# A change to a kernel

A Trainium2 kernel in raw Bass. Each change is traced through the code before it is run; then its result is given, and at the end why.

## The inputs

From the reference program:

~~~python
kernel_name = 'mk_macaron_d1_jaxref_r8_3621d6'
_drawn_inputs = setup_inputs
def setup_inputs(seed: int=0):
    np.random.seed(seed)
    _w = jnp.asarray
    def _L0_attn_setup():
        import jax, jax.numpy as jnp
        import numpy as np
        B, N, DE, H, DH = (2, 128, 128, 16, 64)
        DK = H * DH
        MIN_EXP = -30.0
        EPS = 0.0001
        key = jax.random.key(seed)
        ks = jax.random.split(key, 8)
        def g(i, shape, sc=1.0):
            return jax.random.normal(ks[i], shape, jnp.float32) * sc
        freqs = 10000.0 ** (-np.arange(DH // 2, dtype=np.float64) / (DH // 2))
        omega = jnp.asarray(np.tile(freqs[None, :], (H, 1)), jnp.float32)
        return {'x': g(0, (B, N, DE)), 'Wq': g(1, (DE, 2 * DK), 1.0 / np.sqrt(DE)), 'Wk': g(2, (DE, 2 * DK), 1.0 / np.sqrt(DE)), 'Wv': g(3, (DE, 2 * DK), 1.0 / np.sqrt(DE)), 'Wo': g(4, (2 * DK, DE), 1.0 / np.sqrt(2 * DK)), 'omega': omega, 'mu_raw': g(5, (H,)) - 2.0, 'sigma_raw': g(6, (H,)), 'eta_raw': jnp.ones((H,), jnp.float32), 'gamma_raw': jnp.ones((H,), jnp.float32), 'tau': jnp.ones((H,), jnp.float32), 'nu_raw': jnp.ones((H,), jnp.float32) * 4.0}
    _L0_attn_in = _L0_attn_setup()
    def _L0_ffn_setup():
        import jax, jax.numpy as jnp
        import numpy as np
        B, S, D = (4, 256, 128)
        E, K = (8, 2)
        H = 176
        key = jax.random.key(seed)
        kx, kr, k1, k2, k3 = jax.random.split(key, 5)
        s = 0.02
        return {'x': jax.random.normal(kx, (B, S, D), dtype=jnp.float32), 'w_router': jax.random.normal(kr, (E, D), dtype=jnp.float32) * s, 'w1': jax.random.normal(k1, (E, D, H), dtype=jnp.float32) * s, 'w2': jax.random.normal(k2, (E, H, D), dtype=jnp.float32) * s, 'w3': jax.random.normal(k3, (E, D, H), dtype=jnp.float32) * s}
    _L0_ffn_in = _L0_ffn_setup()
    _d = {'L0_attn_x': _L0_attn_in['x'], 'L0_attn_Wq': _L0_attn_in['Wq'], 'L0_attn_Wk': _L0_attn_in['Wk'], 'L0_attn_Wv': _L0_attn_in['Wv'], 'L0_attn_Wo': _L0_attn_in['Wo'], 'L0_attn_omega': _L0_attn_in['omega'], 'L0_attn_mu_raw': _L0_attn_in['mu_raw'], 'L0_attn_sigma_raw': _L0_attn_in['sigma_raw'], 'L0_attn_eta_raw': _L0_attn_in['eta_raw'], 'L0_attn_gamma_raw': _L0_attn_in['gamma_raw'], 'L0_attn_tau': _L0_attn_in['tau'], 'L0_attn_nu_raw': _L0_attn_in['nu_raw'], 'L0_ffn_w_router': _L0_ffn_in['w_router'], 'L0_ffn_w1': _L0_ffn_in['w1'], 'L0_ffn_w2': _L0_ffn_in['w2'], 'L0_ffn_w3': _L0_ffn_in['w3']}
    _x0 = _d['L0_attn_x']
    _d['L0_attn_x'] = jax.random.normal(jax.random.fold_in(jax.random.key(seed), 1), (8, 512, 128), dtype=_x0.dtype)
    del _x0
    return _d
def setup_inputs(seed=0):
    import zlib
    import numpy as np
    out = dict(_drawn_inputs(seed))
    spreads = {'L0_attn_eta_raw': (1.0, 0.6),
     'L0_attn_gamma_raw': (1.0, 0.6),
     'L0_attn_tau': (1.0, 0.2),
     'L0_attn_nu_raw': (4.0, 0.6)}
    factors = {'L0_ffn_w_router': 8.0, 'L0_ffn_w1': 8.0, 'L0_ffn_w2': 8.0, 'L0_ffn_w3': 8.0}
    for name, (base, spread) in spreads.items():
        noise = np.random.default_rng([zlib.crc32(name.encode()), seed]).standard_normal(out[name].shape)
        drawn = base * np.exp(spread * noise) if base else spread * noise
        out[name] = jnp.asarray(drawn.astype(out[name].dtype))
    for name, factor in factors.items():
        out[name] = (out[name] * factor).astype(out[name].dtype)
    return out
~~~

## The kernel

This version passes the check below. Parts that the changes do not touch are left out, as marked.

~~~python
from contextlib import ExitStack
import numpy as np
import concourse.bass as bass
from concourse import mybir
F32 = mybir.dt.float32
F32R = mybir.dt.float32r
ALU = mybir.AluOpType
ACT = mybir.ActivationFunctionType
AX = mybir.AxisListType
P = 128
D = 128
B, N = 8, 512
TILES = N // P
TT = B * TILES
H, DH = 16, 64
NE, FH = 8, 176
HC = NE * FH // P
LN_EPS = 1e-5
# ... lines 19 to 22 left out
HIGHEST = 3.0e38
OFF = {0: 0, 2: 128, 3: 512, 1: 1024}
ORDER = (0, 2, 3, 1)
SW = 1280
# ... lines 27 to 37 left out
def mm3(pe, out, lhs, rhs, start, stop):
    pe.matmul(out, lhs[1], rhs[0], start=start, stop=False)
    pe.matmul(out, lhs[0], rhs[1], start=False, stop=False)
    return pe.matmul(out, lhs[0], rhs[0], start=False, stop=stop)
# ... lines 42 to 58 left out
        self.out = out
def dense_phase(nc, s, layer):
    first, last_phase = layer == 0, layer == 1
# ... lines 62 to 81 stand in the diff
            "y_slot", "y_out", "y_turned", "x_done", "stored"))
        var_done, ln_done, root_done, rstd_done, dve = (sem(n) for n in (
            "var_done", "ln_done", "root_done", "rstd_done", "dve"))
        xn_dve, xn_act, xt_done, xhi_done, xlo_done = (sem(n) for n in (
            "xn_dve", "xn_act", "xt_done", "xhi_done", "xlo_done"))
        logit_done, gap_done, exp_done, w_done, wexp_dve, wexp_act, wb_done = (sem(n) for n in (
            "logit_done", "gap_done", "exp_done", "w_done", "wexp_dve", "wexp_act", "wb_done"))
        if first:
# ... lines 90 to 97 left out
            stats = sb("stats", [P, TT, 6])
# ... lines 99 to 105 left out
            head_sem, wr_in, ident_in, w13_in, w2_in, angle_in, cst_in, wvo_in = (sem(n) for n in (
                "head_sem", "wr_in", "ident_in", "w13_in", "w2_in", "angle_in", "cst_in", "wvo_in"))
            sm_e, sm_ln, wr_hi, wr_lo, w13_hi, w13_lo, w2_hi, w2_lo = (sem(n) for n in (
                "sm_e", "sm_ln", "wr_hi", "wr_lo", "w13_hi", "w13_lo", "w2_hi", "w2_lo"))
            wv_t, wv_sb, wp_mm, wp_hi, wp_lo = (sem(n) for n in ("wv_t", "wv_sb", "wp_mm", "wp_hi", "wp_lo"))
            ang_done, turns_done, wrap_done, abs_done, cos_done, sin_done, trig_out = (sem(n) for n in (
                "ang_done", "turns_done", "wrap_done", "abs_done", "cos_done", "sin_done", "trig_out"))
            stats_raw = sem("stats_raw")
# ... lines 114 to 119 stand in the diff
        COPY, TURN, ADD, STATS, AGGR = range(1, 6)
        GROUPS = ((0, 2), (2, 5), (5, 8))
# ... lines 122 to 124 left out
        EXP_AT = (None, 14, 47)
        EXPAND_AT = {b: (b - 1) * HC + 8 for b in range(2, B)}
        SPREAD_AT = {b: (b - 1) * HC + 9 for b in range(1, B)}
        REFINED = {1: 2, 2: 3, 5: 4, 7: 5}
        AGAIN_AT = {0: 51, 1: 53, 2: 62, 3: 76, 4: 82, 5: 84} if first else {}
        VALUE_AT = (24, 34, 56, 67) if first else ()
        PIECES = ((0, 2), (2, 5), (5, HC))
# ... lines 132 to 136 left out
        def scratch(g):
            bank = w_bank[(1, 0, 1)[g]]
            n = (GROUPS[g][1] - GROUPS[g][0]) * TILES
            part = lambda lo: bank[:, lo * GT * NE:lo * GT * NE + n * NE].rearrange("p (t e) -> p t e", e=NE)
            return bank[:, 0:n * 2 * NE].rearrange("p (t a e) -> p t a e", a=2, e=NE), part(2), part(3), part(4)
        def at(table, e):
# ... lines 143 to 148 left out
        def tiles(b0, b1):
            return slice(b0 * TILES, b1 * TILES)
# ... lines 151 to 154 left out
        def _(sp):
# ... lines 156 to 204 left out
        def _(pe):
            def turn_x(j, bank):
                pe.wait_ge(xn_act, j + 1)
                if j < 2:
                    pe.wait_ge(xn_dve, j + 1)
                else:
                    pe.wait_ge(xlo_done, j)
                for q in range(TILES):
                    last = pe.transpose(bank[:, q * P:(q + 1) * P], xn[:, j % 2, q], s.ident[:])
                last.then_inc(xt_done, 1)
            def route(b):
# ... lines 216 to 220 left out
                for q in range(TILES):
                    toks = slice((b * TILES + q) * P, (b * TILES + q + 1) * P)
# ... lines 223 to 226 left out
                last.then_inc(logit_done, 1)
            def spread(b):
                if b == 0:
                    pe.wait_ge(wexp_dve, 1)
# ... lines 231 to 237 stand in the diff
                                        wexp[:, b % 2, q].rearrange("p e j -> p (e j)"), s.ident[:])
                last.then_inc(wb_done, 1)
            def products(e):
                c, k, par = e // HC, e % HC, e % 2
                hid_cols = slice(k * P, (k + 1) * P)
                up_cols = slice((HC + k) * P, (HC + k + 1) * P)
                toks = slice(c * N, (c + 1) * N)
                xT = (s.xT[0][:, toks], s.xT[1][:, toks])
# ... lines 246 to 268 left out
            def value_turn(g):
                pe.wait_ge(wvo_in, 32)
                pe.wait_ge(hid_done, VALUE_AT[g] // HC * HC)
# ... lines 272 to 274 left out
            def value_product(g):
                pe.wait_ge(wv_sb, g + 1)
                for k in range(4):
                    last = pe.matmul(value_bank(g)[:, k * P:(k + 1) * P], wvT[:, k * P:(k + 1) * P], wo_raw[:, g * 4 + k],
                                     start=True, stop=True)
# ... lines 280 to 294 stand in the diff
                if b is not None:
                    wait(pe, x_done, e // HC)
                    turn_x(b, turn_bank(b, e))
                b = at(AGAIN_AT, e)
                if b is not None:
                    wait(pe, x_done, e // HC)
# ... lines 301 to 331 left out
        def _(a):
            def do_silu(e):
                par = e % 2
                a.wait_ge(guw_done, e + 1)
                wait(a, gated_done, e - 1)
                a.activation(silu[:, par], g_bank[par], ACT.Silu).then_inc(silu_done, 1)
# ... lines 338 to 341 left out
            def root(n, b0, b1):
                nc.scalar.preload_act_table_set("natural_log_exp_and_others")
                a.wait_ge(var_done, n + 1)
                a.activation(root_y[:, tiles(b0, b1)], var[:, tiles(b0, b1)], ACT.Ln).then_inc(ln_done, 1)
                a.wait_ge(ln_done, n + 1)
                a.activation(root_y[:, tiles(b0, b1)], root_y[:, tiles(b0, b1)], ACT.Exp,
                             scale=-0.5).then_inc(root_done, 1)
            def normalise(j, q0, q1):
                b = j % B
                if q0 == 0:
                    wait(a, xt_done, j - 1)
                for q in range(q0, q1):
                    t = b * TILES + q
                    last = a.activation(xn[:, j % 2, q], s.x_sb[:, t, :], ACT.Identity,
                                        bias=shift[:, t:t + 1], scale=rstd[:, t:t + 1])
                if q1 == TILES:
                    last.then_inc(xn_act, 1)
            def high(j, bank):
                b = j % B
                a.wait_ge(xt_done, j + 1)
                a.activation(s.xT[0][:, b * N:(b + 1) * N], bank, ACT.Copy).then_inc(xhi_done, 1)
            def exponentials(g):
                n = (GROUPS[g][1] - GROUPS[g][0]) * TILES
                a.wait_ge(gap_done, g + 1)
                a.activation(e_s[:, 0:n], gap[:, 0:n], ACT.Exp).then_inc(exp_done, 1)
# ... lines 367 to 371 left out
            def weights_high(n):
                cols = slice(PIECES[n][0] * P, PIECES[n][1] * P)
                a.activation(s.w13[0][:].rearrange("p (a c) -> p a c", a=2)[:, :, cols], w13_raw[:, :, cols],
                             ACT.Copy).then_inc(w13_hi, 1)
            def down_high(n):
                cols = slice(PIECES2[n][0] * P, PIECES2[n][1] * P)
# ... lines 378 to 390 left out
            if first:
                nc.scalar.preload_act_table_set("natural_log_exp_and_others")
                a.wait_ge(sm_e, 1)
                a.activation(sc[:, 0, 0:H], head_in[:, 0], ACT.Exp, scale=-1.0).then_inc(sm_ln, 1)
                a.activation(sc[:, 2], sc[:, 1], ACT.Exp, scale=-1.0).then_inc(sm_ln, 1)
                a.wait_ge(sm_e, 2)
                a.activation(sc[:, 4], sc[:, 3], ACT.Ln).then_inc(sm_ln, 1)
                a.wait_ge(sm_e, 3)
                a.activation(sc[:, 10, 0:H], sc[:, 8, 3 * H:4 * H], ACT.Ln).then_inc(sm_ln, 1)
# ... lines 400 to 419 stand in the diff
            expand(1)
            for e in range(SLOTS):
                c, k, par = e // HC, e % HC, e % 2
# ... lines 423 to 426 left out
                a.activation(hid_hi[:, par], hid[:, par], ACT.Copy).then_inc(hi_done, 1)
# ... lines 428 to 433 left out
                if b is not None:
                    high(B + b, turn_bank(b, e))
                b = at(EXPAND_AT, e)
                if b is not None:
                    expand(b)
# ... lines 439 to 445 stand in the diff
                    root(4, 3, 6)
# ... lines 447 to 454 stand in the diff
                        normalise(j0 + b, TILES // 2, TILES)
                if first and e == 83:
                    a.wait_ge(s.S["w_in"], 16)
                    a.activation(s.wqk0[0], s.wqk_raw, ACT.Copy).then_inc(s.S["w_hi"], 1)
# ... lines 459 to 486 left out
        def _(g):
            def weights_low(n):
                cols = slice(PIECES[n][0] * P, PIECES[n][1] * P)
# ... lines 490 to 511 left out
        def _(v):
            count = [0]
            def step(ins):
                count[0] += 1
                ins.then_inc(dve, 1)
                v.wait_ge(dve, count[0])
# ... lines 518 to 528 left out
            def variance(b0, b1):
                ts(var[:, tiles(b0, b1)], s.mv[:, tiles(b0, b1), 1], LN_EPS, None, ALU.add).then_inc(var_done, 1)
# ... lines 531 to 542 left out
            def normalise(j, q0, q1):
                b = j % B
                for q in range(q0, q1):
                    t = b * TILES + q
                    last = ts(xn[:, j % 2, q], s.x_sb[:, t, :], s.mv[:, t, 0:1], rstd[:, t:t + 1],
                              ALU.subtract, ALU.mult)
                last.then_inc(xn_dve, 1)
            def low(j, bank):
                b = j % B
                cols = slice(b * N, (b + 1) * N)
                v.wait_ge(xhi_done, j + 1)
                tt(s.xT[1][:, cols], bank, s.xT[0][:, cols].bitcast(F32), ALU.subtract).then_inc(xlo_done, 1)
            wide = lambda x, n: x.unsqueeze(2).broadcast_to([P, n, NE])
            flat = lambda x: x.rearrange("p t e -> p (t e)")
            def size(g):
                return (GROUPS[g][1] - GROUPS[g][0]) * TILES
            def route_gap(g):
                n = size(g)
                both, logits, _, _ = scratch(g)
                v.wait_ge(logit_done, GROUPS[g][1])
                step(v.tensor_copy(second[:, 0:n], both[:, :, 1]))
                step(tt(logits, both[:, :, 0], second[:, 0:n], ALU.add))
                step(v.tensor_reduce(sm[:, 0, 0:n], logits, AX.X, ALU.max))
                tt(gap[:, 0:n], logits, wide(sm[:, 0, 0:n], n), ALU.subtract).then_inc(gap_done, 1)
            def prio(n):
                return s.prio[:].unsqueeze(1).broadcast_to([P, n, NE])
            def prefer(pick, k, n, out):
                step(tt(pick, pick, prio(n), ALU.mult))
                step(v.tensor_reduce(sm[:, k, 0:n], pick, AX.X, ALU.max))
                step(tt(out, pick, wide(sm[:, k, 0:n], n), ALU.is_equal))
            def route_first(g):
                n = size(g)
                _, logits, pick, _ = scratch(g)
                step(tt(pick, logits, wide(sm[:, 0, 0:n], n), ALU.is_equal))
            def route_rest(g):
                n = size(g)
                _, _, pick, rest = scratch(g)
                v.wait_ge(gap_done, g + 1)
                step(stt(rest, pick, -HIGHEST, gap[:, 0:n], ALU.mult, ALU.add))
            def route_second(g):
                n = size(g)
                _, _, _, rest = scratch(g)
                step(v.tensor_reduce(sm[:, 0, 0:n], rest, AX.X, ALU.max))
                step(tt(rest, rest, wide(sm[:, 0, 0:n], n), ALU.is_equal))
            def route_both(g):
                n = size(g)
                _, _, pick, rest = scratch(g)
                step(tt(pick, pick, second[:, 0:n], ALU.add))
            def route_weights(g):
                n = size(g)
                _, _, pick, _ = scratch(g)
                v.wait_ge(exp_done, g + 1)
                step(v.tensor_reduce(sm[:, 1, 0:n], e_s[:, 0:n], AX.X, ALU.add))
                step(v.reciprocal(sm[:, 2, 0:n], sm[:, 1, 0:n]))
                step(tt(pick, pick, wide(sm[:, 2, 0:n], n), ALU.mult))
                tt(w[:, tiles(*GROUPS[g])], pick, e_s[:, 0:n], ALU.mult).then_inc(w_done, 1)
# ... lines 599 to 602 left out
            def weigh(e):
                c, k, par = e // HC, e % HC, e % 2
                if k == 0:
                    v.wait_ge(wb_done, c + 1)
                v.wait_ge(gated_done, e + 1)
                wait(v, lo_done, e - 1)
                tt(hid[:, par], w_bank[c % 2], gated[:, par], ALU.mult).then_inc(hid_done, 1)
# ... lines 610 to 690 left out
            if first:
# ... lines 692 to 697 left out
                aggregate(0, 2)
                variance(0, 2)
# ... lines 700 to 723 stand in the diff
                moments(3)
            for e in range(SLOTS):
                c, k = e // HC, e % HC
                weigh(e)
# ... lines 728 to 737 left out
                for g in (1, 2):
# ... lines 739 to 744 left out
                    if e == ROUTE_AT[g] + 3:
                        route_rest(g)
                        route_second(g)
                    if e == ROUTE_AT[g] + 4:
                        prefer(scratch(g)[3], 2, size(g), second[:, 0:size(g)])
                        route_both(g)
# ... lines 751 to 756 stand in the diff
                    moments(4)
                if e == 1:
                    aggregate(4, 5)
                    variance(2, 5)
# ... lines 761 to 826 left out
def attention_phase(nc, s):
    PAIRS = H * B
    with ExitStack() as ctx:
        sb = lambda name, shape, dt=F32: ctx.enter_context(nc.sbuf_tensor(name, shape, dt))
        sem = lambda name: ctx.enter_context(nc.semaphore(name))
# ... lines 832 to 847 left out
        stats = sb("stats_at", [P, TILES, 6])
        S = s.S
# ... lines 850 to 856 left out
        late_xn = (val_odd[6], val_odd[7])
        scratch = s.p7[:, N - 4 * TILES:N - 2 * TILES], s.p7[:, N - 2 * TILES:N]
# ... lines 859 to 862 left out
        def live(i, r):
            return not isinstance(i, int) or 0 <= i * 16 + r < PAIRS
        def parity(r):
            return (r // B) % 2
# ... lines 867 to 872 stand in the diff
            if isinstance(i, int) and not 0 < i * 2 + r // B + 1 < H:
                return None
            return r // B + 1
        @block.sync
        def _(sp):
# ... lines 878 to 901 left out
        def _(pe):
            def scores(i, r):
                n = i * 16 + r
                wait(pe, S["rot_done"], n + 1)
                wait(pe, S["trc_done"], n - 1)
# ... lines 907 to 910 left out
            def norms(i, r):
                n = i * 16 + r
# ... lines 913 to 918 stand in the diff
                for I in range(TILES):
                    last = pe.matmul(s.p5[:, I:I + 1], squares[:, I * P:(I + 1) * P], s.ones[:, 0:1],
                                     start=True, stop=True)
                last.then_inc(S["q2_done"], 1)
            def project(i, r):
# ... lines 924 to 930 left out
                toks = slice(b * N, (b + 1) * N)
# ... lines 932 to 943 left out
            def values(i, r):
                b = r % B
                if live(i, r + 1):
                    wait(pe, S["qn_done"], i * 16 + r + 2)
                    wait(pe, S["norm_done"], i * 16 + r + 2)
# ... lines 949 to 953 left out
            def turn_x(j):
                pe.wait_ge(S["late_xn"], j + 1)
                wait(pe, S["late_lo"], j)
# ... lines 957 to 962 stand in the diff
                    pe.wait_ge(S["late_lo"], 2)
                wait(pe, S["trc_done"], n + 1)
# ... lines 965 to 968 left out
                for I in range(TILES):
                    for J in range(I + 1):
                        last = pe.matmul(s.p7[:, I * P:(I + 1) * P], turned[:, OFF[I] + J * P:OFF[I] + (J + 1) * P],
# ... lines 972 to 991 stand in the diff
            def build(part, i, off):
                h, par = i * 2 + off, off % 2
                if part == EXP:
                    a.wait_ge(S["w_in"], h * 16 + 16)
                    wait(a, S["qk_done"], (h - 1) * B)
                    a.activation(wqk[par][0][:], wqk_raw[:], ACT.Copy).then_inc(S["w_hi"], 1)
                    a.wait_ge(S["arg_done"], h + 1)
                    a.activation(decay[par][:], decay[par][:], ACT.Exp).then_inc(S["decay_done"], 1)
                elif part == LN:
# ... lines 1001 to 1004 left out
                    a.activation(lam[par][:], decay2[:], ACT.Ln, bias=hp[par][:, A_PLUS_B:A_PLUS_B + 1],
                                 scale=hp[par][:, NEG_A:NEG_A + 1]).then_inc(S["lnv_done"], 1)
# ... lines 1007 to 1014 left out
            def key_norms(i, r):
# ... lines 1016 to 1018 left out
                a.activation(knorm[:], s.p6[:], ACT.Identity,
                             bias=hp[par][:, NEG_NU_A:NEG_NU_A + 1]).then_inc(S["norm_done"], 1)
# ... lines 1021 to 1049 left out
            def late_root():
                a.wait_ge(S["late_var"], 1)
                a.activation(s.late_root, s.late_var, ACT.Ln).then_inc(S["late_ln"], 1)
                a.wait_ge(S["late_ln"], 1)
                a.activation(s.late_root, s.late_root, ACT.Exp, scale=-0.5).then_inc(S["late_root"], 1)
            def late_normalise(j):
                a.wait_ge(S["late_rstd"], 1)
                for q in range(TILES):
                    k = j * TILES + q
                    last = a.activation(late_xn[j][:, q * P:(q + 1) * P], s.x_sb[:, 6 * TILES + k, :], ACT.Identity,
                                        bias=s.late_shift[:, k:k + 1], scale=s.late_rstd[:, k:k + 1])
                last.then_inc(S["late_xn"], 1)
# ... lines 1062 to 1072 stand in the diff
                    late_normalise(0)
                    late_normalise(1)
                if live(i, r):
# ... lines 1076 to 1082 left out
                for part in (EXP, LN):
                    if building(part, i, r):
                        build(part, i, building(part, i, r))
                if live(i, r + 2):
                    square(i, r + 2)
                if live(i, r) and parity(r) == 0:
# ... lines 1089 to 1094 stand in the diff
            def build(i, off):
                h, par = i * 2 + off, off % 2
                g.wait_ge(S["lnv_done"], h + 1)
                apart(g, S["pool_passed"])
                g.tensor_scalar(lam[par][:], lam[par][:], hp[par][:, LAM_SCALE:LAM_SCALE + 1],
                                hp[par][:, NEG_LN_NU:NEG_LN_NU + 1], ALU.mult, ALU.add).then_inc(S["lam0_done"], 1)
            def rotate(i, r):
                n = i * 16 + r
                wait(g, S["cos_done"], n + 1)
                wait(g, S["crossed_in"], 32 * (n + 1))
                wait(g, S["s_done"], n)
                g.tensor_tensor(rot[:], by_cos[:], crossed[:], ALU.add).then_inc(S["rot_done"], 1)
            def spread(i, r):
                n, par = i * 16 + r, parity(r)
                wait(g, S["decay_done"], i * 2 + r // B + 1)
                wait(g, S["norm_done"], n + 1)
                wait(g, S["w_done"], n)
                for I in ORDER:
                    last = g.tensor_tensor(ek[:, span(I)], decay[par][:, span(I)], knorm[:, 0:(I + 1) * P], ALU.mult)
                last.then_inc(S["ek_done"], 1)
# ... lines 1115 to 1124 left out
        def _(v):
# ... lines 1126 to 1160 left out
                v.scalar_tensor_tensor(s.pS[:, 0:SW], s.pS[:, 0:SW], -2.0, ek[:], ALU.mult, ALU.add).then_inc(S["w_done"], 1)
# ... lines 1162 to 1173 left out
            def accumulate(i, r):
                n, b = i * 16 + r, r % B
                v.wait_ge(S["av_done"], n + 1)
                v.wait_ge(S["rinv_done"], n + 1)
                for I in range(TILES):
                    xt = s.x_sb[:, b * TILES + I, :]
                    last = v.scalar_tensor_tensor(xt, s.p7[:, I * P:(I + 1) * P], rinv[:, r % 4, I:I + 1], xt,
                                                  ALU.mult, ALU.add)
                last.then_inc(S["acc_done"], 1)
            def moments(r, n):
                b = r % B
                v.wait_ge(S["acc_done"], n + 1)
                for I in range(TILES):
                    last = v.bn_stats(stats[:, I, :], s.x_sb[:, b * TILES + I, :])
# ... lines 1188 to 1194 stand in the diff
                wait(v, trig_in[par], (i + r // 16) * 128 + 128)
                wait(v, S["crossed_in"], 32 * n)
                v.tensor_tensor(two(by_sin[:]), two(s.pQK[:]), both(sin[par]), ALU.mult).then_inc(S["bs_done"], 1)
                wait(v, S["rot_done"], n)
                v.tensor_tensor(two(by_cos[:]), two(s.pQK[:]), both(cos[par]), ALU.mult).then_inc(S["cos_done"], 1)
            def late_moments():
                for I in range(TILES):
                    last = v.bn_stats(stats[:, I, :], s.x_sb[:, 7 * TILES + I, :])
                last.then_inc(S["late_stat"], 1)
# ... lines 1204 to 1208 left out
                v.tensor_scalar(s.late_var, s.mv[:, LATE, 1], LN_EPS, None, ALU.add).then_inc(S["late_var"], 1)
            def late_refine():
                t, mean = scratch
                v.wait_ge(S["late_root"], 1)
                v.tensor_copy(t, s.late_root).then_inc(S["late_step"], 1)
                v.wait_ge(S["late_step"], 1)
                v.tensor_tensor(t, t, s.late_root, ALU.mult).then_inc(S["late_step"], 1)
                v.wait_ge(S["late_step"], 2)
                v.tensor_tensor(t, t, s.late_var, ALU.mult).then_inc(S["late_step"], 1)
                v.wait_ge(S["late_step"], 3)
                v.tensor_scalar(t, t, -0.5, 1.5, ALU.mult, ALU.add).then_inc(S["late_step"], 1)
                v.wait_ge(S["late_step"], 4)
                v.tensor_tensor(s.late_rstd, t, s.late_root, ALU.mult).then_inc(S["late_step"], 1)
                v.tensor_scalar(mean, s.mv[:, LATE, 0], -1.0, None, ALU.mult).then_inc(S["late_step"], 1)
                v.wait_ge(S["late_step"], 6)
                v.tensor_tensor(s.late_shift, mean, s.late_rstd, ALU.mult).then_inc(S["late_rstd"], 1)
            def late_low(j):
                cols = slice((6 + j) * N, (7 + j) * N)
# ... lines 1227 to 1242 stand in the diff
                if live(i, r + 2):
                    turn_parts(i, r + 2)
                if live(i, r - 1):
# ... lines 1246 to 1253 left out
                    late_moments()
                if i == 0 and r == 0:
# ... lines 1256 to 1261 stand in the diff
        sb = lambda name, shape, dt=F32: ctx.enter_context(nc.sbuf_tensor(name, shape, dt))
        ps = lambda name, shape: ctx.enter_context(nc.psum_tensor(name, shape, F32))
        s = Shared(args, out)
        s.trig_d = nc.dram_tensor("trig_d", [3, H, DH // 2, N], F32, kind="Internal").ap()
        s.x_sb = sb("x_sb", [P, TT, D])
        s.xT = [sb(f"xT_{h}", [P, B * N], F32R) for h in ("hi", "lo")]
        s.mv = sb("mv", [P, TT, 2])
        s.w13 = [sb(f"w13_{h}", [P, 2 * HC * P], F32R) for h in ("hi", "lo")]
        s.w2s = [sb(f"w2_{h}", [P, HC * P], F32R) for h in ("hi", "lo")]
        s.wr = sb("wr", [P, 2 * NE], F32R)
        s.wp = [sb(f"wp_{h}", [P, H * P], F32R) for h in ("hi", "lo")]
        s.params = sb("params", [P, H, NPAR])
        s.ident = sb("ident", [P, P])
# ... lines 1275 to 1277 left out
        s.prio = sb("prio", [P, NE])
        s.pS = ps("pS", [P, 3 * N])
        s.pQK = ps("pQK", [P, 2 * N])
        s.pV = ps("pV", [P, 2 * N])
        s.p5, s.p6, s.p7 = s.pV[:, 0:N], s.pV[:, N:2 * N], ps("p7", [P, N])
        s.early = sb("early", [P, 3 * HC * P + 16 * N])
        at = [0]
        def part(n):
            at[0] += n
            return s.early[:, at[0] - n:at[0]]
# ... lines 1288 to 1291 left out
        s.late_var, s.late_root, s.late_rstd, s.late_shift = (part(2 * TILES) for _ in range(4))
        at[0] = 3 * HC * P
        s.by_sin, s.by_cos, s.crossed, s.squares, s.rot = (part(2 * N) for _ in range(5))
        s.u, s.z, s.knorm = part(SW), part(SW), part(N)
        names = ("w_in trig_in0 trig_in1 w_hi w_lo hp_done arg_done decay_done decay2_done lnv_done lam0_done "
# ... lines 1297 to 1304 stand in the diff
def kernel(**inputs):
    import concourse.bacc as bacc
# ... lines 1307 to 1341 left out
~~~

## The check

Each version is built for the chip and then run in the instruction-level simulator with its race detector on. The run must end, and the outputs must be finite and agree with the reference within bounds. A version can fail by a data race, a semaphore race, a deadlock, NaN or inf, wrong values, a read of memory that it has not written, or a refusal by the build. The simulator fills memory that was never written with NaN and refuses most reads of bytes that still belong to an earlier tile.

## Change 1, to the kernel above

~~~diff
--- before.py
+++ after.py
@@ -62,20 +62,25 @@
     tag = f"_d{layer}"
     with ExitStack() as ctx:
         sb = lambda name, shape, dt=F32: ctx.enter_context(nc.sbuf_tensor(name + tag, shape, dt))
-        sem = lambda name: ctx.enter_context(nc.semaphore(name + tag))
-        silu = sb("silu", [P, 2, N])
+        sem = lambda name: s.D1[name] if last_phase and name in s.D1 else ctx.enter_context(nc.semaphore(name + tag))
+        silu = s.silu1 if last_phase else sb("silu", [P, 2, N])
         gated = sb("gated", [P, 2, N])
         hid = sb("hid", [P, 2, N])
         hid_hi = sb("hid_hi", [P, 2, N], F32R)
         hid_lo = sb("hid_lo", [P, 2, N], F32R)
         yT = sb("yT", [P, N])
-        wexp = sb("wexp", [P, 2, TILES, NE, P // NE])
-        xn = sb("xn", [P, 2, TILES, P])
-        var, root_y, rstd, shift = (sb(n, [P, TT]) for n in ("var", "root_y", "rstd", "shift"))
         GT = 3 * TILES
-        sm = sb("sm", [P, 4, GT])
-        gap, e_s, second = (sb(n, [P, GT, NE]) for n in ("gap", "e_s", "second"))
-        w = sb("w", [P, TT, NE])
+        if last_phase:
+            wexp, xn, w, sm = s.wexp1, s.xn1, s.w1_, s.sm1
+            var, root_y, rstd, shift = s.var1, s.root1, s.rstd1, s.shift1
+            gap, e_s, second = s.gap1, s.e_s1, s.second1
+        else:
+            wexp = sb("wexp", [P, 2, TILES, NE, P // NE])
+            xn = sb("xn", [P, 2, TILES, P])
+            var, root_y, rstd, shift = (sb(n, [P, TT]) for n in ("var", "root_y", "rstd", "shift"))
+            sm = sb("sm", [P, 4, GT])
+            gap, e_s, second = (sb(n, [P, GT, NE]) for n in ("gap", "e_s", "second"))
+            w = sb("w", [P, TT, NE])
         guw_done, silu_done, gated_done, hid_done, hi_done, lo_done = (sem(n) for n in (
             "guw_done", "silu_done", "gated_done", "hid_done", "hi_done", "lo_done"))
         y_slot, y_out, y_turned, x_done, stored = (sem(n) for n in (
@@ -114,6 +119,8 @@
             x_in = [sem(f"x_in{q}") for q in range(4)]
         g_bank = (s.pS[:, 0:N], s.pQK[:, 0:N])
         u_bank = (s.pS[:, N:2 * N], s.pQK[:, N:2 * N])
+        if last_phase:
+            g_bank, u_bank = g_bank[::-1], u_bank[::-1]
         y_bank = (s.p6[:], s.p7[:])
         w_bank = (s.p5[:], s.pS[:, 2 * N:3 * N])
         SLOTS = B * HC
@@ -231,7 +238,7 @@
                 else:
                     pe.wait_ge(wexp_act, b)
                     wait(pe, hid_done, (b - 1) * HC)
-                if first and b in REFINED:
+                if b in REFINED and (first or b < 3):
                     pe.wait_ge(rstd_done, REFINED[b])
                 for q in range(TILES):
                     last = pe.transpose(w_bank[b % 2][:, q * P:(q + 1) * P],
@@ -280,15 +287,14 @@
                 last.then_inc(wp_mm, 1)
             if first:
                 pe.wait_ge(ident_in, 16)
-            turn_x(0, y_bank[0])
-            turn_x(1, y_bank[1])
-            if first:
+                turn_x(0, y_bank[0])
+                turn_x(1, y_bank[1])
                 pe.wait_ge(wr_lo, 1)
-            route(0)
-            route(1)
-            products(0)
-            products(1)
-            spread(0)
+                route(0)
+                route(1)
+                products(0)
+                products(1)
+                spread(0)
             for e in range(SLOTS):
                 c, k = e // HC, e % HC
                 b = at(TURN_AT, e)
@@ -400,20 +406,16 @@
                 a.wait_ge(wr_in, 32)
                 a.activation(s.wr[:, 0:NE], wr_raw[:], ACT.Copy).then_inc(wr_hi, 1)
                 root(0, 0, 2)
-            else:
-                root(0, 0, B)
-            a.wait_ge(rstd_done, 1)
-            normalise(0, TILES // 2, TILES)
-            normalise(1, TILES // 2, TILES)
-            high(0, y_bank[0])
-            high(1, y_bank[1])
-            if first:
+                a.wait_ge(rstd_done, 1)
+                normalise(0, TILES // 2, TILES)
+                normalise(1, TILES // 2, TILES)
+                high(0, y_bank[0])
+                high(1, y_bank[1])
                 a.wait_ge(w13_in, 32)
                 for n in range(len(PIECES)):
                     weights_high(n)
-            exponentials(0)
-            do_silu(0)
-            if first:
+                exponentials(0)
+                do_silu(0)
                 a.wait_ge(w2_in, 16)
                 for n in range(len(PIECES2)):
                     down_high(n)
@@ -439,7 +441,7 @@
                 if first and e == 2:
                     root(1, 2, 5)
                 if e in EXP_AT:
-                    if first:
+                    if first or e == EXP_AT[1]:
                         root(EXP_AT.index(e) + 1, *((5, B), (0, 3))[EXP_AT.index(e) - 1])
                     exponentials(EXP_AT.index(e))
                 if first and e == 72:
@@ -447,8 +449,7 @@
                 for j0, table in ((0, TURN_AT), (B, AGAIN_AT)):
                     b = at(table, e + 2)
                     if b is not None:
-                        if first:
-                            a.wait_ge(rstd_done, (2 if b < 5 else 3) if j0 == 0 else 4 + b // 3)
+                        a.wait_ge(rstd_done, (2 if b < 5 else 3) if j0 == 0 else 4 + b // 3)
                         normalise(j0 + b, 0, TILES // 2)
                     b = at(table, e + 1)
                     if b is not None:
@@ -700,24 +701,21 @@
                 v.wait_ge(wr_hi, 1)
                 tt(s.wr[:, NE:2 * NE], wr_raw[:], s.wr[:, 0:NE].bitcast(F32), ALU.subtract).then_inc(wr_lo, 1)
                 refine(0, 0, 2, w_bank[0])
-            else:
-                variance(0, B)
-                refine(0, 0, B, w_bank[0])
-            v.wait_ge(rstd_done, 1)
-            normalise(0, 0, TILES // 2)
-            normalise(1, 0, TILES // 2)
-            low(0, y_bank[0])
-            low(1, y_bank[1])
-            route_gap(0)
-            route_first(0)
-            prefer(scratch(0)[2], 1, size(0), scratch(0)[2])
-            route_rest(0)
-            route_second(0)
-            prefer(scratch(0)[3], 2, size(0), second[:, 0:size(0)])
-            route_both(0)
-            route_weights(0)
-            v.wait_ge(w_done, 1)
-            v.tensor_copy(wexp[:, 0], w[:, tiles(0, 1)].unsqueeze(3).broadcast_to([P, TILES, NE, P // NE])).then_inc(wexp_dve, 1)
+                v.wait_ge(rstd_done, 1)
+                normalise(0, 0, TILES // 2)
+                normalise(1, 0, TILES // 2)
+                low(0, y_bank[0])
+                low(1, y_bank[1])
+                route_gap(0)
+                route_first(0)
+                prefer(scratch(0)[2], 1, size(0), scratch(0)[2])
+                route_rest(0)
+                route_second(0)
+                prefer(scratch(0)[3], 2, size(0), second[:, 0:size(0)])
+                route_both(0)
+                route_weights(0)
+                v.wait_ge(w_done, 1)
+                v.tensor_copy(wexp[:, 0], w[:, tiles(0, 1)].unsqueeze(3).broadcast_to([P, TILES, NE, P // NE])).then_inc(wexp_dve, 1)
             gate(0)
             if first:
                 moments(2)
@@ -751,6 +749,12 @@
                     if e == ROUTE_AT[g] + 5:
                         route_weights(g)
                 if not first:
+                    if e == 1:
+                        refine(1, 2, 5, w_bank[1])
+                    if e == 10:
+                        variance(5, B)
+                    if e == 19:
+                        refine(2, 5, B, w_bank[0])
                     continue
                 if e == 0:
                     aggregate(2, 4)
@@ -867,6 +871,13 @@
         def values_made(i, r):
             return i * B + (r // 16) * B + (r % B + 1 if parity(r) == 0 else B)
         FRONT, EXP, LN, LAM, MASK = 1, 2, 3, 4, 5
+        D = s.D1
+        head_x = (s.pQK[:, 0:N], s.pQK[:, N:2 * N])
+        pair = slice(0, 2 * TILES)
+        choice = s.p6.rearrange("p (k t e) -> p k t e", k=8, e=NE)
+        both_logits = s.p6[:, 0:4 * TILES * NE].rearrange("p (t a e) -> p t a e", a=2, e=NE)
+        logits, pick, rest = choice[:, 2], choice[:, 3], choice[:, 4]
+        wide = lambda x: x.unsqueeze(2).broadcast_to([P, 2 * TILES, NE])
         def building(part, i, r):
             if r % B != part:
                 return None
@@ -913,6 +924,8 @@
                 wait(pe, S["sq_done"], n + 1)
                 wait(pe, S["norm_done"], n)
                 wait(pe, S["qn_done"], n)
+                if n == PAIRS - 1:
+                    pe.wait_ge(D["rstd_done"], 1)
                 if live(i, r - 2) and parity(r - 2) == 0:
                     wait(pe, S["val_done"], values_made(i, r - 2))
                 pe.matmul(s.p6[:], s.ones[:], squares[:, N:2 * N], start=True, stop=True).then_inc(S["kn_done"], 1)
@@ -957,6 +970,41 @@
                 for q in range(TILES):
                     last = pe.transpose(s.p7[:, q * P:(q + 1) * P], late_xn[j][:, q * P:(q + 1) * P], s.ident[:])
                 last.then_inc(S["late_xt"], 1)
+            def head_turn(j):
+                pe.wait_ge(D["xn_act"], j + 1)
+                pe.wait_ge(S["sq_done"], PAIRS)
+                pe.wait_ge(S["cos_done"], PAIRS)
+                for q in range(TILES):
+                    last = pe.transpose(head_x[j][:, q * P:(q + 1) * P], s.xn1[:, j, q], s.ident[:])
+                last.then_inc(D["xt_done"], 1)
+            def head_route(b):
+                pe.wait_ge(D["xlo_done"], b + 1)
+                pe.wait_ge(S["norm_done"], PAIRS)
+                for q in range(TILES):
+                    t = b * TILES + q
+                    toks = slice(t * P, (t + 1) * P)
+                    pe.matmul(both_logits[:, t].rearrange("p a e -> p (a e)"), s.xT[0][:, toks], s.wr[:],
+                              start=True, stop=False)
+                    last = pe.matmul(both_logits[:, t, 0], s.xT[1][:, toks], s.wr[:, 0:NE], start=False, stop=True)
+                last.then_inc(D["logit_done"], 1)
+            def head_products(bank):
+                pe.wait_ge(D["xlo_done"], 2)
+                xT = (s.xT[0][:, 0:N], s.xT[1][:, 0:N])
+                for j, cols in enumerate((slice(0, P), slice(HC * P, (HC + 1) * P))):
+                    last = mm3(pe, bank[:, j * N:(j + 1) * N], tuple(h[:, cols] for h in s.w13), xT, True, True)
+                last.then_inc(D["guw_done"], 1)
+            def head_products_next(bank):
+                pe.wait_ge(S["trc_done"], PAIRS)
+                xT = (s.xT[0][:, 0:N], s.xT[1][:, 0:N])
+                for j, cols in enumerate((slice(P, 2 * P), slice((HC + 1) * P, (HC + 2) * P))):
+                    last = mm3(pe, bank[:, j * N:(j + 1) * N], tuple(h[:, cols] for h in s.w13), xT, True, True)
+                last.then_inc(D["guw_done"], 1)
+            def head_spread():
+                pe.wait_ge(D["wexp_dve"], 1)
+                for q in range(TILES):
+                    last = pe.transpose(s.p5[:, q * P:(q + 1) * P],
+                                        s.wexp1[:, 0, q].rearrange("p e j -> p (e j)"), s.ident[:])
+                last.then_inc(D["wb_done"], 1)
             def weigh(i, r):
                 n = i * 16 + r
                 if n == 0:
@@ -972,20 +1020,35 @@
                                          val[:, J * P:(J + 1) * P], start=(J == 0), stop=(J == I))
                 last.then_inc(S["av_done"], 1)
             def a_step(i, r):
+                n = i * 16 + r
                 if live(i, r):
                     scores(i, r)
+                if n == PAIRS - 1:
+                    head_route(0)
+                    head_route(1)
                 if live(i, r + 1):
                     norms(i, r + 1)
                 if live(i, r + 2):
                     project(i, r + 2)
                 if i == 0 and r in (0, 1):
                     turn_x(r)
+                if n == PAIRS - 2:
+                    head_turn(0)
+                if n == PAIRS:
+                    weigh(i, r - 2)
                 if live(i, r - 1):
                     turn(i, r - 1)
+                if n == PAIRS - 2:
+                    head_turn(1)
                 if live(i, r) and parity(r) == 0:
                     values(i, r)
-                if live(i, r - 2):
+                if n == PAIRS:
+                    head_products(s.pQK)
+                elif live(i, r - 2):
                     weigh(i, r - 2)
+                if n == PAIRS + 1:
+                    head_spread()
+                    head_products_next(s.pS)
             steps(nc.tensor, a_step)
         @block.scalar
         def _(a):
@@ -1062,11 +1125,36 @@
             def late_high(j):
                 a.wait_ge(S["late_xt"], j + 1)
                 a.activation(s.xT[0][:, (6 + j) * N:(7 + j) * N], s.p7[:], ACT.Copy).then_inc(S["late_hi"], 1)
+            def head_root(n, b0, b1):
+                at_ = slice(b0 * TILES, b1 * TILES)
+                a.wait_ge(D["var_done"], n + 1)
+                a.activation(s.root1[:, at_], s.var1[:, at_], ACT.Ln).then_inc(D["ln_done"], 1)
+                a.wait_ge(D["ln_done"], n + 1)
+                a.activation(s.root1[:, at_], s.root1[:, at_], ACT.Exp, scale=-0.5).then_inc(D["root_done"], 1)
+            def head_normalise(j):
+                a.wait_ge(D["rstd_done"], 1)
+                for q in range(TILES):
+                    t = j * TILES + q
+                    last = a.activation(s.xn1[:, j, q], s.x_sb[:, t, :], ACT.Identity,
+                                        bias=s.shift1[:, t:t + 1], scale=s.rstd1[:, t:t + 1])
+                last.then_inc(D["xn_act"], 1)
+            def head_high(j):
+                a.wait_ge(D["xt_done"], j + 1)
+                a.activation(s.xT[0][:, j * N:(j + 1) * N], head_x[j], ACT.Copy).then_inc(D["xhi_done"], 1)
             def a_step(i, r):
+                n = i * 16 + r
                 if live(i, r - 1):
                     soften(i, r - 1)
+                if n == PAIRS - 3:
+                    head_root(0, 0, 2)
+                if n == PAIRS:
+                    a.wait_ge(D["gap_done"], 1)
+                    a.activation(s.e_s1[:, pair], s.gap1[:, pair], ACT.Exp).then_inc(D["exp_done"], 1)
+                    head_root(1, 2, 5)
                 if live(i, r + 1):
                     key_norms(i, r + 1)
+                if n == PAIRS - 2:
+                    head_normalise(1)
                 if i == 0 and r == -1:
                     build(LN, 0, 0)
                 if i == 0 and r == 0:
@@ -1089,6 +1177,15 @@
                     values_out(i, r)
                 if i == 0 and r == -1:
                     late_root()
+                if n == PAIRS - 3:
+                    head_normalise(0)
+                if n == PAIRS - 2:
+                    head_high(0)
+                    head_high(1)
+                if n == PAIRS:
+                    nc.scalar.preload_act_table_set("silu_and_others")
+                    a.wait_ge(D["guw_done"], 1)
+                    a.activation(s.silu1[:, 0], s.pQK[:, 0:N], ACT.Silu).then_inc(D["silu_done"], 1)
             steps(nc.scalar, a_step)
         @block.gpsimd
         def _(g):
@@ -1188,7 +1285,8 @@
                 last.then_inc(S["stat_done"], 1)
                 v.wait_ge(S["stat_done"], n + 1 - (H - 1) * B)
                 for I in range(TILES):
-                    v.bn_aggr(s.mv[:, b * TILES + I, :], stats[:, I, :])
+                    last = v.bn_aggr(s.mv[:, b * TILES + I, :], stats[:, I, :])
+                last.then_inc(S["mv_done"], 1)
             def turn_parts(i, r):
                 n, par = i * 16 + r, parity(r)
                 wait(v, S["qk_done"], n + 1)
@@ -1227,16 +1325,78 @@
                 v.wait_ge(S["late_hi"], j + 1)
                 v.tensor_tensor(s.xT[1][:, cols], s.p7[:], s.xT[0][:, cols].bitcast(F32),
                                 ALU.subtract).then_inc(S["late_lo"], 1)
+            def head_variance(b0, b1):
+                at_ = slice(b0 * TILES, b1 * TILES)
+                v.wait_ge(S["mv_done"], b1)
+                v.tensor_scalar(s.var1[:, at_], s.mv[:, at_, 1], LN_EPS, None, ALU.add).then_inc(D["var_done"], 1)
+            steps_done = [0]
+            def step(ins):
+                steps_done[0] += 1
+                ins.then_inc(D["head_step"], 1)
+                v.wait_ge(D["head_step"], steps_done[0])
+            def head_refine():
+                t, mean = s.p5[:, N - 4 * TILES:N - 2 * TILES], s.p5[:, N - 2 * TILES:N]
+                v.wait_ge(D["root_done"], 1)
+                step(v.tensor_copy(t, s.root1[:, pair]))
+                step(v.tensor_tensor(t, t, s.root1[:, pair], ALU.mult))
+                step(v.tensor_tensor(t, t, s.var1[:, pair], ALU.mult))
+                step(v.tensor_scalar(t, t, -0.5, 1.5, ALU.mult, ALU.add))
+                step(v.tensor_tensor(s.rstd1[:, pair], t, s.root1[:, pair], ALU.mult))
+                step(v.tensor_scalar(mean, s.mv[:, pair, 0], -1.0, None, ALU.mult))
+                v.tensor_tensor(s.shift1[:, pair], mean, s.rstd1[:, pair], ALU.mult).then_inc(D["rstd_done"], 1)
+            def head_low(j):
+                cols = slice(j * N, (j + 1) * N)
+                v.wait_ge(D["xhi_done"], j + 1)
+                v.tensor_tensor(s.xT[1][:, cols], head_x[j], s.xT[0][:, cols].bitcast(F32),
+                                ALU.subtract).then_inc(D["xlo_done"], 1)
+            prio = s.prio[:].unsqueeze(1).broadcast_to([P, 2 * TILES, NE])
+            top = s.sm1[:, 0:3, pair]
+            def head_gap():
+                v.wait_ge(D["logit_done"], 2)
+                step(v.tensor_copy(s.second1[:, pair], both_logits[:, :, 1]))
+                step(v.tensor_tensor(logits, both_logits[:, :, 0], s.second1[:, pair], ALU.add))
+                step(v.tensor_reduce(top[:, 0], logits, AX.X, ALU.max))
+                v.tensor_tensor(s.gap1[:, pair], logits, wide(top[:, 0]), ALU.subtract).then_inc(D["gap_done"], 1)
+            def head_first():
+                step(v.tensor_tensor(pick, logits, wide(top[:, 0]), ALU.is_equal))
+                step(v.tensor_tensor(pick, pick, prio, ALU.mult))
+                step(v.tensor_reduce(top[:, 1], pick, AX.X, ALU.max))
+                step(v.tensor_tensor(pick, pick, wide(top[:, 1]), ALU.is_equal))
+                v.wait_ge(D["gap_done"], 1)
+                step(v.scalar_tensor_tensor(rest, pick, -HIGHEST, s.gap1[:, pair], ALU.mult, ALU.add))
+            def head_second():
+                step(v.tensor_reduce(top[:, 0], rest, AX.X, ALU.max))
+                step(v.tensor_tensor(rest, rest, wide(top[:, 0]), ALU.is_equal))
+                step(v.tensor_tensor(rest, rest, prio, ALU.mult))
+                step(v.tensor_reduce(top[:, 2], rest, AX.X, ALU.max))
+                step(v.tensor_tensor(s.second1[:, pair], rest, wide(top[:, 2]), ALU.is_equal))
+                step(v.tensor_tensor(pick, pick, s.second1[:, pair], ALU.add))
+            def head_weights():
+                v.wait_ge(D["exp_done"], 1)
+                step(v.tensor_reduce(top[:, 1], s.e_s1[:, pair], AX.X, ALU.add))
+                step(v.reciprocal(top[:, 2], top[:, 1]))
+                step(v.tensor_tensor(pick, pick, wide(top[:, 2]), ALU.mult))
+                v.tensor_tensor(s.w1_[:, pair], pick, s.e_s1[:, pair], ALU.mult).then_inc(D["w_done"], 1)
+                v.wait_ge(D["w_done"], 1)
+                v.wait_ge(S["rot_done"], PAIRS)
+                v.tensor_copy(s.wexp1[:, 0], s.w1_[:, 0:TILES].unsqueeze(3).broadcast_to(
+                    [P, TILES, NE, P // NE])).then_inc(D["wexp_dve"], 1)
             def a_step(i, r):
                 if i == 0 and r == 0:
                     late_refine()
+                n = i * 16 + r
+                if n == PAIRS:
+                    accumulate(i, r - 3)
                 if live(i, r - 1):
                     peaks(i, r - 1)
+                if n == PAIRS - 1:
+                    head_low(0)
+                    head_low(1)
                 if live(i, r):
                     distances(i, r)
                 if live(i, r + 1):
                     query_norms(i, r + 1)
-                if live(i, r - 3):
+                if live(i, r - 3) and n != PAIRS:
                     accumulate(i, r - 3)
                 if isinstance(i, int) and (H - 1) * B <= i * 16 + r - 3 < PAIRS:
                     moments(r - 3, i * 16 + r - 3)
@@ -1256,6 +1416,17 @@
                     build_back(0, 0)
                 if i == 0 and r in (0, 1):
                     late_low(r)
+                if n == PAIRS - 4:
+                    head_variance(0, 2)
+                if n == PAIRS - 3:
+                    head_refine()
+                if n == PAIRS - 1:
+                    head_variance(2, 5)
+                    head_gap()
+                    head_first()
+                if n == PAIRS:
+                    head_second()
+                    head_weights()
             steps(nc.vector, a_step)
 def program(nc, args, out):
     with ExitStack() as ctx:
@@ -1297,8 +1468,22 @@
                  "lam_done qk_done bs_done crossed_in cos_done sq_done rot_done norm_done q2_done qn_done kn_done "
                  "ek_done s_done w_done t_done relu_done ln_done zred_done exp_done v_done "
                  "val_done tr_done trc_done av_done rinv_done acc_done stat_done dve_passed pool_passed sp_passed "
-                 "late_stat late_mv late_var late_ln late_root late_rstd late_step late_xn late_xt late_hi late_lo")
+                 "late_stat late_mv late_var late_ln late_root late_rstd late_step late_xn late_xt late_hi late_lo mv_done")
         s.S = {n: ctx.enter_context(nc.semaphore(n)) for n in names.split()}
+        names = ("guw_done silu_done var_done ln_done root_done rstd_done xn_act xt_done xhi_done xlo_done "
+                 "logit_done gap_done exp_done w_done wexp_dve wb_done head_step")
+        s.D1 = {n: ctx.enter_context(nc.semaphore(n + "_d1")) for n in names.split()}
+        at[0] = 0
+        s.xn1 = part(2 * N).rearrange("p (j q t) -> p j q t", j=2, q=TILES)
+        at[0] = SW
+        s.var1, s.root1, s.rstd1, s.shift1 = (part(TT) for _ in range(4))
+        s.sm1 = part(4 * 3 * TILES).rearrange("p (k t) -> p k t", k=4)
+        s.gap1, s.e_s1, s.second1 = (part(3 * TILES * NE).rearrange("p (t e) -> p t e", e=NE) for _ in range(3))
+        s.w1_ = part(TT * NE).rearrange("p (t e) -> p t e", e=NE)
+        at[0] = 3 * HC * P + 2 * N
+        s.wexp1 = part(2 * N).rearrange("p (a t e j) -> p a t e j", a=2, t=TILES, e=NE)
+        at[0] = 3 * HC * P + 10 * N
+        s.silu1 = part(2 * N).rearrange("p (a t) -> p a t", a=2)
         dense_phase(nc, s, 0)
         attention_phase(nc, s)
         dense_phase(nc, s, 1)
~~~

### Trace

1. Hunks in order.
   - `dense_phase` names: for `last_phase`, semaphores come from `s.D1`, and `silu`, `wexp`, `xn`, `w`, `sm`, `var` and others become slices of `s.early`.
   - `g_bank`, `u_bank` are reversed in the last phase.
   - `spread` waits on `rstd_done` for b = 1, 2 in the last phase.
   - PE, ACT and DVE prologues become first-only.
   - ACT `root` at e = 14 in both phases; the `rstd_done` wait before `normalise` is now unconditional.
   - DVE gains refine(1) at e=1, variance(5,B) at 10, refine(2) at 19.
   - Attention: new names on `s.p6`, `s.pQK`, a `rstd_done` wait in `norms`, PE head functions, moved `weigh`, ACT head functions, `mv_done`, DVE head functions, moved `accumulate`.
   - `program`: `mv_done`, `s.D1`, and slices at 0, SW=1280, 5248 and 9344.

2. Loop numbers. PAIRS = 128 and n = 16i+r. Does `n == PAIRS` misfire with a symbolic i? The printed `i == 0 and r == 0` guards would misfire likewise and emit `late_refine` inside the loop, so in the version that passes either i is never symbolic or a symbolic comparison is false. The `steps` function itself is left out.

3. Variance chain. `moments(r - 3, ...)` starts at pair 120, so DVE steps 123 and 124 make `mv_done` 1 and 2. `head_variance(0, 2)` closes step 124 and waits `mv_done` 2. ACT step 125 `head_root(0)` gets `var_done` 1. DVE step 125 `head_refine` gets `root_done` 1 and makes `rstd_done` 1. ACT ends step 125 with `head_normalise(0)`. No ring of waits appears here.

4. Does the refine scratch in `s.p5` collide with PE? `query_norms(126)` precedes it on DVE in step 125; its lines are left out, but it consumes what `norms(126)` writes. The next p5 writer is norms(127) at PE step 126, and `if n == PAIRS - 1: pe.wait_ge(D["rstd_done"], 1)` stands before its matmuls. `values` runs only for parity 0, so 125 to 127 write no values. That access is ordered.

5. `head_turn` writes the two halves of `pQK`. Readers there are `square` (ACT) and `turn_parts` (DVE). For pair 127 both run in step 125, and the code waits `sq_done` and `cos_done` at 128. The sine product also reads the bank, but is issued before the cosine product on the strict-FIFO DVE. `head_high` rewrites `xT[0]` columns 0 to 1023 after `xt_done`, which PE posts after every project in its order; the Trainium skill's page on TensorE says matmuls complete in program order.

6. Waits in steps 126 and 127.
   - PE 126: scores, norms(127), head_turn(0), turn(125), head_turn(1). The last needs `xn_act` 2, which ACT posts after soften(125) and key_norms(127). key_norms(127) needs norms(127), issued earlier on PE.
   - ACT ends 126 with `head_high(0)` and `(1)`, needing `xt_done` 2, after soften(125) that turn(125) needs.
   - DVE 127: peaks(126), then both `head_low`.
   - PE 127: scores(127), then `head_route` needing `xlo_done` 1 and 2 and `norm_done` 128, the latter from ACT step 126.
   - `head_gap` needs `logit_done` 2. Every producer stands earlier in its queue.

7. Steps 128 and 129. PE: weigh(126), turn(127), `head_products(s.pQK)`. weigh(126) frees p7 only after accumulate(125), which DVE now does first in step 128; weigh(125) was PE step 127, so `av_done` 126 comes. Without that move `head_weights` would not matter, and accumulate(125) would follow peaks(127), which needs nothing that comes after weigh(126), so no loop arises. DVE then runs peaks(127), moments(125) and the head work; `exp_done` comes from ACT after soften(127). `head_root(1)` needs `var_done` 2, made in DVE step 127 after moments(124) gives `mv_done` 5. PE 129: weigh(127), `head_spread`, `head_products_next`. This ends.

8. Operands. The PSUM page of the Trainium skill warns that VectorE reads a second PSUM tensor input as zeros. `logits` adds PSUM to `second1`; `rest` uses `pick` and `gap1`; the final weight uses `pick` and `e_s1`; `shift1` uses `mean` and `rstd1`; `head_low` uses PSUM and `xT`. Each has one PSUM input, and all the writes into PSUM are fp32.

9. p6 layout. `both_logits` is columns 0 to 127; `choice[:, 2..4]` is 128 to 319. No overlap. Each token tile's accumulation is opened and finished before the next `start=True`, so clearing the bank's bits harms nothing. DVE waits for the last tile.

10. Product banks. The reversal makes `g_bank[0] = pQK[:, 0:N]` and `u_bank[0] = pQK[:, N:2*N]`, as `head_products` writes; slot 1 is pS, as `head_products_next` writes after `trc_done` 128, the form of guard `scores` uses. Weight columns k=0 and k=1 match `hid_cols` and `up_cols`. pQK is reused after `xlo_done` 2. `silu1[:, 0]` is written after `guw_done` 1.

11. Semaphore bases in the last phase. Head leaves guw 2, silu 1, xt/xhi/xlo/xn_act 2, logit 2, gap/exp/w 1, wexp_dve and wb 1, var and root 2, rstd 1. These equal what the removed prologue left, apart from the variance count. refine(1) meets root 2 and makes rstd 2; variance(5,B) at e=10 makes var 3; ACT root(2) at e=14 makes root 3; refine(2) at e=19 makes rstd 3. spread(1) at e=9 waits 2 and spread(2) at e=20 waits 3. `xn_dve` restarts at 0, but its printed wait is only for j < 2, now skipped; later tiles are normalised on ACT.

12. refine(2) uses `w_bank[0]` at e=19, where group 1 routes. Its exponentials are at e=14 and weights at `ROUTE_AT[1] + 5`; `ROUTE_AT` is left out. Both are DVE work, and batch 0's weights end at e=10. spread(2) is held by rstd 3.

13. Buffers. by_sin 4224, by_cos 5248, u 9344: `wexp1` lies on by_cos, and `rot_done` 128 covers its last reader. `silu1` lies on u; `guw_done` follows turn(127) on PE, itself after soften(127). `xn1` at 0 to 1023 and the rest at 1280 to 1999 lie on parts whose names (lines 1288 to 1291) are left out. If they belong to the even head, they are dead after pair 119; if any serves head 15, it would be overwritten. The printed lines do not decide this. Local `D = s.D1` also hides the global D, and unseen uses in `attention_phase` cannot be excluded.

14. Weighing. No printed line shows a cycle, an unguarded bank or an illegal operand. The riskiest printed access is the p5 scratch, closed by the `rstd_done` wait in `norms`. The remaining risk is the unseen owners of early 0 to 1999, where a race would show first. The forecast is a pass.

Verdict before the run: it passes the check (chance of passing: 73 in 100).

### Result

The version passed the check. It also gave the right result on a Trainium2 chip.

## Why change 1 passed

A near version failed with a data race:

~~~text
RaceCondition: Single-core race (core 0)
READ(mv) without proper synchronization with prior op WRITE(mv) which is DVE instruction #2816, but this READ is only synchronized with DVE instructions through #2815.
Prior Instruction I-20344 : DVE BNStatsAggregate wait:S[stat_done]>=2 out=[dt.float32@mv_set+8:[[64, 128], [1, 2]]] in=[dt.float32@stats_at_set:[[24, 128], [1, 6]]] 
[cut]
~~~

From that version to this one:

~~~diff
--- before.py
+++ after.py
@@ -1286,5 +1286,6 @@
                 v.wait_ge(S["stat_done"], n + 1 - (H - 1) * B)
                 for I in range(TILES):
-                    v.bn_aggr(s.mv[:, b * TILES + I, :], stats[:, I, :])
+                    last = v.bn_aggr(s.mv[:, b * TILES + I, :], stats[:, I, :])
+                last.then_inc(S["mv_done"], 1)
             def turn_parts(i, r):
                 n, par = i * 16 + r, parity(r)
@@ -1327,4 +1328,5 @@
             def head_variance(b0, b1):
                 at_ = slice(b0 * TILES, b1 * TILES)
+                v.wait_ge(S["mv_done"], b1)
                 v.tensor_scalar(s.var1[:, at_], s.mv[:, at_, 1], LN_EPS, None, ALU.add).then_inc(D["var_done"], 1)
             steps_done = [0]
@@ -1467,5 +1469,5 @@
                  "ek_done s_done w_done t_done relu_done ln_done zred_done exp_done v_done "
                  "val_done tr_done trc_done av_done rinv_done acc_done stat_done dve_passed pool_passed sp_passed "
-                 "late_stat late_mv late_var late_ln late_root late_rstd late_step late_xn late_xt late_hi late_lo")
+                 "late_stat late_mv late_var late_ln late_root late_rstd late_step late_xn late_xt late_hi late_lo mv_done")
         s.S = {n: ctx.enter_context(nc.semaphore(n)) for n in names.split()}
         names = ("guw_done silu_done var_done ln_done root_done rstd_done xn_act xt_done xhi_done xlo_done "
~~~

The easiest place to break is the new read of `s.mv` by DVE in the step in which DVE wrote it. `head_variance(0, 2)` runs at the end of step 124, where `moments` has issued, earlier in the same step, the four `bn_aggr` of pair 121, batch 1.

The near version had no increment on those writes. Its message names a `BNStatsAggregate` carrying `wait:S[stat_done]>=2`, which is batch 1, writing `mv`. The read was synchronized only through #2815 and the write is #2816. The read is cut from the message; likely it is the `tensor_scalar` on `s.mv[:, at_, 1]` in `head_variance`. `stat_done` covers only the DVE instructions through the last `bn_stats`, not the `bn_aggr` that come after it.

This version puts `last.then_inc(S["mv_done"], 1)` on the last `bn_aggr` and `v.wait_ge(S["mv_done"], b1)` before the read. Pairs 120 and 121 make `mv_done` 2; pair 124 makes it 5 in step 127 before `head_variance(2, 5)`. `head_refine` later reads the means that the same `bn_aggr` wrote, and inherits the wait.

The message reports the missing synchronization, and the Trainium skill's VectorE page gives the rule: the automatic DRAIN after every DVE op does not make a same-engine read-after-write safe; a semaphore does. The chip result is for this version only; no chip run of the near version is shown.

The trace in hindsight. The forecast was right. Step 3 holds the deciding count, `mv_done` 2 before `head_variance(0, 2)`, but treats it only as a possible ring of waits. It does not say that the semaphore orders the `bn_aggr` writes against a read on the same engine, and step 14 names the p5 scratch as the riskiest access instead.

Step 11 is false in "apart from the variance count": the removed prologue ran `root(0, 0, B)` and left `root_done` and `ln_done` at 1, while the head now leaves both at 2.

Step 7 is false in "weigh(126) frees p7": `weigh` writes `s.p7`, and `accumulate` frees it by reading it. In step 12, "Both are DVE work" is false if it takes in the exponentials, which `exponentials` issues on ACT.

Steps 2, 4, 7, 12 and 13 rest partly on left-out lines: `steps`, `query_norms`, the rest of `weigh`, `ROUTE_AT`, and the owners of `early` 0 to 1999. The pass settles the overlay and local `D` doubts of step 13 for this run.

To carry over. When a change adds a DVE read of what an earlier DVE instruction wrote, look for a semaphore on that write, or on a later DVE compute instruction as on the last `bn_aggr` here, and a wait before the read, or for an explicit drain between the two; a wait on an earlier instruction, as `stat_done` here, does not cover it.
